# A change to a kernel

A Trainium2 kernel in Tile for eight cores. Each change is traced through the code before it is run; then its result is given, and at the end why.

## The inputs

From the reference program:

~~~python
kernel_name = 'mk_seq_postln_d2_jaxref_r8_374d21'
~~~

The reference program's inputs, by name, type and shape, before any split over the cores:

~~~text
L0_attn_x: bfloat16 [32, 256, 128]
L0_attn_W_qkv: bfloat16 [384, 128]
L0_attn_b_qkv: bfloat16 [384]
L0_attn_W_out: bfloat16 [128, 128]
L0_attn_b_out: bfloat16 [128]
L0_ffn_gate_w: bfloat16 [8, 128]
L0_ffn_w1: bfloat16 [8, 128, 128]
L0_ffn_b1: bfloat16 [8, 128]
L0_ffn_w2: bfloat16 [8, 128, 128]
L0_ffn_b2: bfloat16 [8, 128]
L0_ffn_w3: bfloat16 [8, 128, 128]
L0_ffn_b3: bfloat16 [8, 128]
L0_ffn_sw1: bfloat16 [128, 128]
L0_ffn_sb1: bfloat16 [128]
L0_ffn_sw2: bfloat16 [128, 128]
L0_ffn_sb2: bfloat16 [128]
L0_ffn_sw3: bfloat16 [128, 128]
L0_ffn_sb3: bfloat16 [128]
L1_attn_w_qkv: bfloat16 [128, 384]
L1_attn_b_qkv: bfloat16 [384]
L1_attn_w_out: bfloat16 [128, 128]
L1_attn_b_out: bfloat16 [128]
L1_attn_w_gate: bfloat16 [128, 128]
L1_attn_b_gate: bfloat16 [128]
L1_attn_pos_bias: bfloat16 [44, 16]
L1_ffn_gate_w: bfloat16 [8, 128]
L1_ffn_expert_w: bfloat16 [8, 128, 128]
~~~

## The kernel

This version passes the check below. Parts that the changes do not touch are left out, as marked.

~~~python
import numpy as np
import ml_dtypes
import concourse.bass as bass
import concourse.tile as tile
from concourse import mybir
F32 = mybir.dt.float32
BF = mybir.dt.bfloat16
OP = mybir.AluOpType
ACTF = mybir.ActivationFunctionType
AX = mybir.AxisListType
EPS = 1e-5
SLOTS = [4, 3, 2, 1, 0, 8, 6, 16, 12, 32, 24, 64, 48, 128, 96, 192]
PAD = 192
SHIFT, LIM, LOW, TB = (8.0, 20.0), (88.0, 100.0), (24.0, 50.0), 40.0
def input_shard_spec():
    return {"L0_attn_x": (("core_a", "core_b", "hbm"), None, None)}
def _bf(a):
    return np.asarray(a, np.float32).astype(ml_dtypes.bfloat16)
def _host_consts():
    h = np.arange(16)
    slopes = 2.0 ** (-h / 2.0)
    i = np.arange(128)
    T = np.exp(-slopes[None, :, None] * np.abs(i[:, None, None] - i[None, None, :]))
# ... lines 24 to 27 left out
    sel = np.zeros((128, 8, 128))
# ... lines 29 to 31 left out
    lo, hi = n < 128, n >= 128
# ... lines 33 to 48 left out
    rows = np.zeros((4, 8, 2, 4, 2, 256))
    rows[:, :, 0] = augq[:, None, 8:16, None, None].transpose(0, 2, 1, 3, 4, 5).reshape(4, 8, 1, 1, 256)
    rows[:, :, 1] = augk[:, :, 8:16].transpose(1, 2, 0, 3)[:, :, :, None]
    spread = np.zeros((128, 128))
    spread[np.arange(32), np.arange(32) // 8 * 32 + 8 + np.arange(32) % 8] = 1.0
    c = np.concatenate([ident, bones, spread, sel.reshape(128, 1024)], axis=1)
    return _bf(c), _bf(T.reshape(128, 2048)), np.eye(128, dtype=np.float32), _bf(rows.reshape(32, 4096)), np.concatenate([np.abs(i[:, None, None] + np.array([0, 128])[None, :, None] - n[None, None, :]).astype(np.float32).reshape(128, 512), np.tile(-slopes * np.sqrt(8.0), (128, 1)).astype(np.float32)], axis=1)
C_ID, C_BO, C_SP, C_SEL, C_END = 0, 128, 144, 272, 1296
def kernel(tc, ins, outs):
# ... lines 58 to 63 left out
    d_D = nc.inline_tensor(hD, name="kc_dist")
    d_R = nc.inline_tensor(hR, name="kc_rows")
    V, S, P, G = nc.vector, nc.scalar, nc.tensor, nc.gpsimd
    from contextlib import ExitStack
    st = ExitStack()
    with st:
        cp = st.enter_context(tc.sbuf_pool(name="const", bufs=1))
        wp = st.enter_context(tc.sbuf_pool(name="work", bufs=2))
        ps = st.enter_context(tc.psum_pool(name="ps", bufs=1))
        dp = st.enter_context(tc.tile_pool(name="dr", bufs=1, space=bass.MemoryType.DRAM))
        def in_order(i):
            tc.stamp_issue_order_token(i.ins, "act_table")
        BUFS = {"ma": 1, "mb": 1, "s2": 2, "o": 2}
        def bank(tag, shape, dt=F32):
            return ps.tile(shape, dt, tag=tag, bufs=BUFS[tag], name=tag)
        stA = cp.tile([128, 128], BF, name="stA")
        stB = cp.tile([128, 128], BF, name="stB")
        wqe = cp.tile([128, 2, 2, 4, 32], BF, name="wqe")
        stE = cp.tile([128, 128], BF, name="stE")
        V.memset(stE[:], 0.0)
        G.memset(wqe[:], 0.0)
        kM = wp.tile([128, 4, 2, 4, 256], BF, tag="prod", bufs=1, name="kM")
        q_AB = wp.tile([128, 2, 2, 2, 256], BF, tag="xsq0", bufs=1, name="q_AB")
        q_A, q_B = q_AB[:, 0], q_AB[:, 1]
        q_C = wp.tile([128, 4, 2, 256], BF, tag="xsq1", bufs=1, name="q_C")
        V.memset(kM[:, 0:1], 0.0)
        V.memset(kM[:, 1:2], 0.0)
        V.memset(stA[:], 0.0)
        V.memset(stB[:], 0.0)
        G.memset(kM[:, 2:4], 0.0)
        G.memset(q_B[:], 0.0)
        x_sb = cp.tile([128, 8, 128], BF, name="x_sb")
        xv = ins["L0_attn_x"].rearrange("b (t p) c -> p (b t) c", p=128)
        cc_t = cp.tile([128, C_END], BF, name="cc_t")
        wq_sb = cp.tile([128, 3, 128], BF, name="wq_sb")
        bqkv = ins["L0_attn_b_qkv"]
        b1qkv = ins["L1_attn_b_qkv"]
        LD = nc.sync.dma_start
        sp_order = tc.manual_schedule(engines={mybir.EngineType.SP, mybir.EngineType.Pool, mybir.EngineType.PE, mybir.EngineType.DVE})
        sp_order.__enter__()
        LD(out=wq_sb[:], in_=ins["L0_attn_W_qkv"].rearrange("(k p) i -> p k i", p=128))
        S.dma_start(out=cc_t[:, 0:C_SEL], in_=d_c[:, 0:C_SEL])
        dR = d_R.rearrange("(j r) (k g i m) -> j r k g i m", j=4, k=2, g=4, i=2)
        rt = cp.tile([32, 2, 2, 512], BF, name="rt")
        S.dma_start(out=rt[:], in_=d_R.rearrange("r (k g m) -> r k g m", k=2, g=4)[:, :, 0:2])
        LD(out=x_sb[:, 0:4, :], in_=xv[:, 0:4, :])
        LD(out=stE[4:12, :].rearrange("g (j r) -> g j r", j=4)[:, :, 0:8], in_=bqkv[0:256].rearrange("(g j d) -> g j d", g=8, j=4))
        LD(out=stE[2:4, :], in_=bqkv[0:256].rearrange("(k c) -> k c", k=2))
        LD(out=stE[0:1, :], in_=ins["L0_attn_b_out"][:].unsqueeze(0))
        LD(out=stE[1:2, :], in_=bqkv[256:384].unsqueeze(0))
        LD(out=cc_t[:, C_SEL:C_END], in_=d_c[:, C_SEL:C_END])
        T_sb = cp.tile([128, 16, 128], BF, name="T_sb")
        LD(out=T_sb[:, 0:4], in_=d_T[:, 0:512].rearrange("p (h n) -> p h n", h=4))
        LD(out=x_sb[:, 4:8, :], in_=xv[:, 4:8, :])
        for j in range(4):
            LD(out=q_B[32 * j + 8:32 * j + 16], in_=dR[j][:, 0, 2:4])
        for j in range(4):
            LD(out=kM[32 * j + 8:32 * j + 16, 2:4, :, j, :], in_=dR[j][:, 1, 2:4])
        LD(out=T_sb[:, 4:16], in_=d_T[:, 512:2048].rearrange("p (h n) -> p h n", h=12))
        idf = cp.tile([128, 128], F32, name="idf")
        w1_sb = cp.tile([128, 9, 128], BF, name="w1_sb")
        w3_sb = cp.tile([128, 9, 128], BF, name="w3_sb")
        w2_sb = cp.tile([128, 9, 128], BF, name="w2_sb")
        b2a = cp.tile([128, 128], BF, name="b2a")
        pbb = cp.tile([128, 44, 16], BF, name="pbb")
        wqkv1 = cp.tile([128, 384], BF, name="wqkv1")
        wg1 = cp.tile([128, 128], BF, name="wg1")
        wo1 = cp.tile([128, 128], BF, name="wo1")
        ew_sb = cp.tile([128, 8, 128], BF, name="ew_sb")
        vpad = dp.tile([4, PAD + 256, 128], BF, name="vpad")
        cdr = dp.tile([4, 8, 256], BF, name="cdr")
        zt = cp.tile([96, 256], BF, name="zt")
        wo_sb = cp.tile([128, 128], BF, name="wo_sb")
        mhalf = cp.tile([128, 4], F32, name="mhalf")
        def mid_loads():
            LD(out=wo_sb[:], in_=ins["L0_attn_W_out"][:, :])
            LD(out=pbb[:].rearrange("p a h -> p (a h)"), in_=ins["L1_attn_pos_bias"].rearrange("a h -> (a h)").partition_broadcast(128))
            for j in range(4):
                LD(out=q_C[32 * j + 8:32 * j + 16], in_=dR[j][:, 0])
        def late_loads():
            LD(out=stA[2:3, :], in_=ins["L1_attn_b_out"][:].unsqueeze(0))
            LD(out=stA[3:4, :].rearrange("o (d h) -> o d h", d=8), in_=b1qkv[256:384].rearrange("(h d) -> d h", h=16).unsqueeze(0), allow_slow_non_contiguous=True)
            for nm, r, k in [("L0_ffn_b1", 0, 8), ("L0_ffn_sb1", 8, 1), ("L0_ffn_b3", 9, 8), ("L0_ffn_sb3", 17, 1), ("L0_ffn_gate_w", 18, 8), ("L1_ffn_gate_w", 26, 8)]:
                LD(out=stB[r:r + k, :], in_=ins[nm][:].unsqueeze(0) if k == 1 else ins[nm][:, :])
            LD(out=stB[34:36, :], in_=b1qkv[0:256].rearrange("(k c) -> k c", k=2))
            LD(out=stB[36:37, :].rearrange("o (d h) -> o d h", d=8), in_=ins["L1_attn_b_gate"][:].rearrange("(h d) -> d h", h=16).unsqueeze(0), allow_slow_non_contiguous=True)
            G.memset(mhalf[:], -0.5)
            LD(out=idf[:], in_=d_I[:, :])
        def weight_loads():
            G.memset(b2a[:], 0.0)
            for t, a, b in ((w1_sb, "L0_ffn_w1", "L0_ffn_sw1"), (w3_sb, "L0_ffn_w3", "L0_ffn_sw3"), (w2_sb, "L0_ffn_w2", "L0_ffn_sw2")):
                LD(out=t[:, 8, :], in_=ins[b][:, :])
                LD(out=t[:, 0:8, :], in_=ins[a].rearrange("e d i -> d e i"))
            LD(out=b2a[0:8, :], in_=ins["L0_ffn_b2"][:, :])
            LD(out=b2a[8:9, :], in_=ins["L0_ffn_sb2"][:].unsqueeze(0))
            LD(out=wqkv1[:], in_=ins["L1_attn_w_qkv"][:, :])
            LD(out=wg1[:], in_=ins["L1_attn_w_gate"][:, :])
            wov = ins["L1_attn_w_out"].rearrange("(h d) o -> d h o", h=16)
            for d in range(8):
                LD(out=wo1[16 * d:16 * d + 16, :], in_=wov[d])
            LD(out=ew_sb[:], in_=ins["L1_ffn_expert_w"].rearrange("e d c -> d e c"))
            G.memset(zt[:], 0.0)
            for b in range(4):
                LD(out=vpad[b, 0:PAD, :].rearrange("(p r) c -> p (r c)", p=96), in_=zt[:])
        ident = cc_t[:, C_ID:C_ID + 128]
        bones = cc_t[:, C_BO:C_BO + 16]
        sel = cc_t[:, C_SEL:C_SEL + 1024].rearrange("p (e m) -> p e m", e=8)
        pw = bank("ma", [128, 3, 128], BF)
        for k in range(3):
            P.transpose(pw[:, k, :], wq_sb[:, k, :], ident)
        for k in range(2):
            V.tensor_copy(out=wqe[:, k, :, :, 0:8], in_=pw[:, k, 0:64].rearrange("p (g j d) -> p g j d", g=2, j=4))
        wqT = cp.tile([128, 3, 128], BF, name="wqT")
        S.copy(wqT[:], pw[:])
        wvT = wqT[:, 2, :]
        xT = cp.tile([128, 1024], BF, name="xT")
        def load_xT(hf):
            px = bank("ma" if hf else "mb", [128, 4, 128], BF)
            for t in range(4):
                P.transpose(px[:, t, :], x_sb[:, 4 * hf + t, :], ident)
            yield
            V.tensor_copy(out=xT[:, hf * 512:(hf + 1) * 512], in_=px[:].rearrange("p t c -> p (t c)"))
        colA = cp.tile([128, 16], F32, name="colA")
        def bias_mm(dst, row, start, stop=False, lo=0, hi=128):
            P.matmul(dst, lhsT=sel[:, row, :], rhs=(stE if row < 2 else stA)[:, lo:hi], start=start, stop=stop, skip_group_check=True)
        colB = cp.tile([128, 40], F32, name="colB")
        gTb = cp.tile([128, 8], BF, name="gTb")
        bgh = cp.tile([128, 1], F32, name="bgh")
        woT = cp.tile([128, 128], BF, name="woT")
        def woT_prep():
            p3 = bank("mb", [128, 128], BF)
            P.transpose(p3[:], wo_sb[:], ident)
            yield
            V.tensor_copy(out=woT[:], in_=p3[:])
        def late_prep():
            p2 = bank("mb", [128, 128], BF)
            P.transpose(p2[:], stB[:], ident)
            yield
            V.tensor_copy(out=colB[:], in_=p2[:, 0:40])
            V.tensor_copy(out=gTb[:], in_=p2[:, 18:26])
            V.tensor_scalar(out=bgh[:], in0=colB[:, 36:37], scalar1=0.5, scalar2=None, op0=OP.mult)
        va = cp.tile([128, 8, 16, 9], BF, name="va")
        G.memset(va[:, :, :, 8:9], 1.0)
        G.memset(q_C[:], 0.0)
        def proj_v(hf):
            t = 4 * hf
            pv = bank("ma", [128, 4, 128])
            for u in range(4):
                if u == 2:
                    yield
                P.matmul(pv[:, u, :], lhsT=xT[:, (t + u) * 128:(t + u + 1) * 128], rhs=wvT, start=True, stop=False, skip_group_check=True)
                bias_mm(pv[:, u, :], 1, False, True)
            yield
            V.tensor_copy(out=va[:, t:t + 4, :, 0:8], in_=pv[:].rearrange("p t (h d) -> p t h d", h=16))
        PQ = {}
        def aug_rows(g):
            if g == 0:
                t = bank("s2", [128, 2, 512])
                PQ[g] = [t[:, 0], t[:, 1]]
            else:
                PQ[g] = [bank("ma", [128, 512])[:], bank("mb", [128, 512])[:]]
            for k in range(2):
                P.matmul(PQ[g][k], lhsT=cc_t[0:32, C_SP:C_SP + 128], rhs=rt[:, k, g], start=True, stop=False)
        def proj_qk(g):
            for k in range(2):
                P.matmul(PQ[g][k], lhsT=wqe[:, k, g, :, :].rearrange("p j r -> p (j r)"), rhs=xT[:, 0:512], start=False, stop=True)
            V.tensor_scalar(out=q_A[:, g].rearrange("p b n -> p (b n)"), in0=PQ[g][0], scalar1=colA[:, 4 + g:5 + g], scalar2=None, op0=OP.add)
            for j in range(4):
                r = slice(32 * j, 32 * j + 32)
                src, dst, bias = PQ[g][1][r, :].rearrange("p (b n) -> p b n", b=2), kM[r, g, :, j, :], colA[r, 8 + g:9 + g]
                if g == 0 and j < 2:
                    S.activation(out=dst, in_=src, func=ACTF.Identity, bias=bias)
                else:
                    V.tensor_scalar(out=dst, in0=src, scalar1=bias, scalar2=None, op0=OP.add)
                if j != 3:
                    yield
        qk_dr = dp.tile([2, 128, 2, 2, 256], BF, name="qk_dr")
        SQ = []
        DK = [None, None]
        def dense_qk(hf, ks=(0, 1)):
            if 0 in ks:
                DK[hf] = wp.tile([128, 2, 512], BF, tag="dk", bufs=1, name="dk")
            dk = DK[hf]
            for k in ks:
                pq = bank("ma" if hf else "o", [128, 512])[:]
                P.matmul(pq, lhsT=wqT[:, k, :], rhs=xT[:, hf * 512:(hf + 1) * 512], start=True, stop=True)
                if hf == 0:
                    S.activation(out=dk[:, k, :], in_=pq, func=ACTF.Identity, bias=colA[:, 2 + k:3 + k])
                else:
                    yield
                    V.tensor_scalar(out=dk[:, k, :], in0=pq, scalar1=colA[:, 2 + k:3 + k], scalar2=None, op0=OP.add)
            LD(out=qk_dr[hf].rearrange("c k i n -> c k (i n)"), in_=dk[:])
            if hf == 0:
                SQ.append(wp.tile([128, 2, 3, 512], BF, tag="cB", bufs=2, name="sq"))
            G.tensor_tensor(out=SQ[0][:, hf, 0:2], in0=dk[:], in1=dk[:], op=OP.mult)
            G.tensor_tensor(out=SQ[0][:, hf, 2], in0=dk[:, 0], in1=dk[:, 1], op=OP.mult)
            for j in range(4):
                src = qsrc(hf, j)
                if hf == 0:
                    LD(out=q_B[32 * j:32 * j + 8], in_=src[:, 0, 2:4])
                    for i in range(2):
                        LD(out=kM[32 * j:32 * j + 8, 2:4, i, j, :], in_=src[:, 1, 2:4, i])
                else:
                    LD(out=q_C[32 * j:32 * j + 8], in_=src[:, 0])
        def qsrc(hf, j):
            return qk_dr[hf].rearrange("(g j d) k i n -> j d k g i n", g=4, j=4)[j]
        def next_keys(i):
            for j in range(4):
                LD(out=kM[32 * j:32 * j + 8, :, i, j, :], in_=qsrc(1, j)[:, 1, :, i])
        def q_of(g, b):
            return q_C[:, g, b - 2] if b >= 2 else (q_A[:, g, b] if g < 2 else q_B[:, g - 2, b])
        flag = cp.tile([1, 1], mybir.dt.int32, name="flag")
        mask = cp.tile([128, 1], mybir.dt.int32, name="mask")
        ones16 = cp.tile([16, 128], BF, name="ones16")
        G.memset(ones16[:], 1.0)
        lims = cp.tile([16, 2], F32, name="lims")
        nbones = cp.tile([128, 16], BF, name="nbones")
        G.tensor_scalar(out=nbones[:], in0=bones, scalar1=-1.0, scalar2=None, op0=OP.mult)
        for sl_, w in ((slice(0, 16), 1), (slice(0, 2), 0)):
            G.memset(lims[sl_, 0:1], 8.0 * LIM[w] ** 2)
            G.memset(lims[sl_, 1:2], 8.0 ** 0.5 * LOW[w])
        at_all = cp.tile([128, 4, 2, 128], BF, name="at_all")
        G.memset(at_all[:], 0.0)
        def bound():
            sq = SQ[0]
            n2 = bank("mb", [128, 8, 3, 16])
            for u in range(8):
                for k in range(3):
                    P.matmul(n2[:, u, k, :], lhsT=sq[:, u // 4, k, (u % 4) * 128:(u % 4) * 128 + 128], rhs=nbones[:] if k == 2 else bones, start=True, stop=True)
            yield
            m2 = wp.tile([128, 3, 16], BF, tag="m2", bufs=1, name="m2")
            V.tensor_reduce(out=m2[:], in_=n2[:].rearrange("p u k h -> p k h u"), axis=AX.X, op=OP.max)
            yield
            pt = bank("mb", [16, 3, 128], BF)
            for k in range(3):
                P.transpose(pt[:, k, :], m2[:, k, :], ident)
            yield
            mm = wp.tile([16, 3], F32, tag="mm", bufs=1, name="mm")
            V.tensor_reduce(out=mm[:], in_=pt[:], axis=AX.X, op=OP.max)
            ok = wp.tile([16, 1], BF, tag="ok", bufs=1, name="ok")
            V.tensor_scalar(out=ok[:], in0=mm[:, 0:1], scalar1=mm[:, 1:2], scalar2=lims[:, 0:1], op0=OP.mult, op1=OP.is_le)
            V.scalar_tensor_tensor(out=ok[:], in0=mm[:, 2:3], scalar=lims[:, 1:2], in1=ok[:], op0=OP.is_le, op1=OP.mult)
            yield
            pc = bank("mb", [128, 1])
            P.matmul(pc[:], lhsT=ones16[:], rhs=ok[:], start=True, stop=True)
            yield
            V.tensor_scalar(out=flag[:], in0=pc[0:1, :], scalar1=15.5, scalar2=None, op0=OP.is_le)
            V.tensor_scalar(out=mask[:], in0=pc[:], scalar1=15.5, scalar2=None, op0=OP.is_ge)
            yield
        def slow_attn():
            r8 = float(8 ** 0.5)
            unsafe = nc.values_load(flag[0:1, 0:1], min_val=0, max_val=1)
            with tc.If(unsafe != 0):
                qkx = wp.tile([8, 2, 2, 256], BF, tag="vs", bufs=6, name="qkx")
                fb = wp.tile([128, 2048], F32, tag="cB", bufs=2, name="fb")
                hb = wp.tile([128, 2048], BF, tag="vs", bufs=6, name="hb")
# ... lines 320 to 354 left out
        x1 = cp.tile([128, 8, 128], F32, name="x1")
        def layer_norm(z, dst, nt, eng, sfx=""):
            stt = wp.tile([128, nt, 6], F32, tag="bnst" + sfx, bufs=1, name="bnst")
            mv = wp.tile([128, nt, 2], F32, tag="bnmv" + sfx, bufs=1, name="bnmv")
            rs = wp.tile([128, nt], F32, tag="rs" + sfx, bufs=1, name="rs")
# ... lines 360 to 366 left out
            if "S" in eng:
                nm = wp.tile([128, nt], F32, tag="nm" + sfx, bufs=1, name="nm")
                V.scalar_tensor_tensor(out=nm[:], in0=mv[:, :, 0], scalar=-1.0, in1=rs[:], op0=OP.mult, op1=OP.mult)
            for t in range(nt):
                if eng[t % len(eng)] == "V":
                    V.tensor_scalar(out=dst[:, t, :], in0=z[:, t, :], scalar1=mv[:, t, 0:1], scalar2=rs[:, t:t + 1], op0=OP.subtract, op1=OP.mult)
                else:
                    S.activation(out=dst[:, t, :], in_=z[:, t, :], func=ACTF.Identity, scale=rs[:, t:t + 1], bias=nm[:, t:t + 1])
            yield
        seqg = [(0, 0), (1, 0), (0, 1), (1, 1), (0, 2), (0, 3), (1, 2), (1, 3)] + [(b, g) for b in (2, 3) for g in range(4)]
        pairs = [(b, g, pr) for b, g in seqg for pr in range(2)]
        sq, o_seq = {}, {}
        def scores(n):
            if n >= len(pairs):
                return
            b, g, pr = pairs[n]
            s = sq[n] = bank("s2", [128, 2, 2, 256])
            for mb in range(2):
                for jj in range(2):
                    P.matmul(s[:, jj, mb, :], lhsT=kM[:, g, b % 2, 2 * pr + jj, mb * 128:mb * 128 + 128], rhs=q_of(g, b), start=True, stop=True)
        def values(b, h, o, p):
            for jj in range(2):
                for nb in range(2):
                    for mb in range(2):
                        P.matmul(o[:, nb, h + jj, :], lhsT=p[:, jj, mb, nb * 128:nb * 128 + 128], rhs=va[:, 2 * b + mb, h + jj, :], start=(mb == 0), stop=(mb == 1))
        def attn0_run(hook):
            for n, (b, g, pr) in enumerate(pairs):
                if b not in o_seq:
                    o_seq[b] = bank("o", [128, 2, 16, 9])
                o, s = o_seq[b], sq.pop(n)
                p = wp.tile([128, 2, 2, 256], BF, tag="p", bufs=4, name="p")
                in_order(S.activation(out=p[:], in_=s[:], func=ACTF.Exp, scale=float(8 ** -0.5)))
                h = 4 * g + 2 * pr
                diag = bass.AP(tensor=p[:].tensor, offset=p[:].offset, ap=[p[:].ap[0], [512, 2], [384, 2], [1, 128]])
                V.tensor_tensor(out=diag, in0=diag, in1=T_sb[:, h:h + 2, :].unsqueeze(2).to_broadcast([128, 2, 2, 128]), op=OP.mult)
                scores(n + 2)
                if n:
                    values(*prev)
                prev = (b, h, o, p)
                hook(n)
            values(*prev)
        def attn0_fin(b):
            mt = ("ma", "mb")[b % 2]
            o = o_seq[b]
            r = wp.tile([128, 2, 16], F32, tag="rec", name="rec")
            V.reciprocal(out=r[:], in_=o[:, :, :, 8])
            at = wp.tile([128, 2, 16, 8], BF, tag="at", name="at")
            V.tensor_tensor(out=at[:], in0=o[:, :, :, 0:8], in1=r[:].unsqueeze(3).to_broadcast([128, 2, 16, 8]), op=OP.mult)
            yield
            V.copy_predicated(out=at_all[:, b].rearrange("p t c -> p (t c)"), mask=mask[:].to_broadcast([128, 256]), data=at[:].rearrange("p t h d -> p (t h d)"))
            pt = bank(mt, [128, 2, 128], BF)
            for t in range(2):
                P.transpose(pt[:, t, :], at_all[:, b, t], ident)
            yield
            aT = wp.tile([128, 2, 128], BF, tag="aT", name="aT")
            V.tensor_copy(out=aT[:], in_=pt[:])
            py = bank(mt, [128, 2, 128])
            for t in range(2):
                P.matmul(py[:, t, :], lhsT=aT[:, t, :], rhs=woT[:], start=True, stop=False, skip_group_check=True)
                bias_mm(py[:, t, :], 0, False)
                P.matmul(py[:, t, :], lhsT=ident, rhs=x_sb[:, 2 * b + t, :], start=False, stop=True, skip_group_check=True)
                yield
            ln = layer_norm(py[:], x1[:, 2 * b:2 * b + 2, :], 2, "SV", str(b % 2))
            next(ln)
            yield
            yield
            next(ln)
            yield
        cTs = [cp.tile([128, 512], BF, name=f"cT{h}") for h in range(2)]
        def prep_cT():
            for h in range(2):
                G.memset(cTs[h][:], 0.0)
                G.memset(cTs[h][0:9, :], 1.0)
        def xpose32(src, nt, mt, sfx):
            px = bank(mt, [128, nt, 128])
            for t in range(nt):
                P.transpose(px[:, t, :], src[:, t, :], idf[:])
            xf = wp.tile([128, nt * 128], F32, tag="xf" + sfx, bufs=1, name="xf")
            S.copy(xf[:], px[:].rearrange("p t c -> p (t c)"))
            xh = wp.tile([128, nt * 128], BF, tag="xh" + sfx, bufs=1, name="xh")
            S.copy(xh[:], px[:].rearrange("p t c -> p (t c)"))
            return xh, xf
        def router(l, nt, xh, xf, mt, sfx, res):
            def wt(nm, shape, dt=F32):
                return wp.tile(shape, dt, tag=nm + sfx, bufs=1, name=nm)
# ... lines 452 to 496 left out
        def c_rows(b, c, mt):
            hf, i = divmod(b, 2)
            pc = bank(mt, [8, 2, 128], BF)
            for t in range(2):
                P.transpose(pc[:, t, :], c[:, t, :], ident)
            yield
            cT, cB, sl_ = cTs[hf], CB[hf], slice(256 * i, 256 * i + 256)
            V.tensor_copy(out=cT[0:8, sl_], in_=pc[:].rearrange("p t c -> p (t c)"))
            nc.sync.dma_start(out=cdr[b], in_=cT[0:8, sl_])
            nc.sync.dma_start(out=cB[:, :, sl_], in_=cdr[b].partition_broadcast(128))
            yield
        def run(g):
            for _ in g:
                pass
        x2 = cp.tile([128, 8, 128], F32, name="x2")
        XB, CB, Y0 = [None, None], [None, None], [None, None]
        def ffn0_pre(b):
            hf, i = divmod(b, 2)
            mt, sfx = ("ma", "mb")[i], "f%d" % i
            if i == 0:
                XB[hf] = wp.tile([128, 512], BF, tag="xb%d" % hf, bufs=1, name="xb")
                CB[hf] = wp.tile([128, 8, 512], BF, tag="cB", bufs=2, name="cB")
            px = bank(mt, [128, 2, 128])
            for t in range(2):
                P.transpose(px[:, t, :], x1[:, 2 * b + t, :], idf[:])
            yield
            xh = XB[hf][:, 256 * i:256 * i + 256]
            (S.copy if b == 3 else V.tensor_copy)(xh, px[:].rearrange("p t c -> p (t c)"))
            xl = wp.tile([128, 256], BF, tag="xl" + sfx, bufs=1, name="xl")
            V.tensor_tensor(out=xl[:], in0=px[:].rearrange("p t c -> p (t c)"), in1=xh, op=OP.subtract)
            res = ["tanh"] if b >= 2 else []
            yield from router(0, 2, xh, xl[:], mt, sfx, res)
            yield from c_rows(b, res[0], mt)
        def ffn0(hf, lo, hi):
            xb1, cT, cB = XB[hf], cTs[hf], CB[hf]
            if lo == 0:
                Y0[hf] = bank("o", [128, 4, 128])
            y = Y0[hf]
            order = [8] + list(range(8))
            for i in range(lo, hi):
                e = order[i]
                hh = bank("s2", [128, 2, 512])
                P.matmul(hh[:, 0], lhsT=w1_sb[:, e, :], rhs=xb1[:], start=True, stop=True)
                P.matmul(hh[:, 1], lhsT=w3_sb[:, e, :], rhs=xb1[:], start=True, stop=True)
                sl = wp.tile([128, 512], BF, tag="sl", bufs=4, name="sl")
                in_order(S.activation(out=sl[:], in_=hh[:, 0], func=ACTF.Silu, bias=colB[:, e:e + 1]))
                gg = wp.tile([128, 512], BF, tag="gg", bufs=8, name="gg")
                h3 = wp.tile([128, 512], BF, tag="h3", bufs=3, name="h3")
                S.activation(out=h3[:], in_=hh[:, 1], func=ACTF.Identity, bias=colB[:, 9 + e:10 + e])
                V.tensor_tensor(out=gg[:], in0=h3[:], in1=sl[:], op=OP.mult)
                if e < 8:
                    (G if i in (1, 3, 5, 7) else V).tensor_tensor(out=gg[:], in0=gg[:], in1=cB[:, e, :], op=OP.mult)
                for t in range(4):
                    P.matmul(y[:, t, :], lhsT=gg[:, t * 128:(t + 1) * 128], rhs=w2_sb[:, e, :], start=(i == 0 and t == 0), stop=False, skip_group_check=True)
                if i == 1:
                    for t in range(4):
                        P.matmul(y[:, t, :], lhsT=cT[:, t * 128:(t + 1) * 128], rhs=b2a[:], start=False, stop=False, skip_group_check=True)
                if i == 3:
                    for t in range(4):
                        P.matmul(y[:, t, :], lhsT=idf[:], rhs=x1[:, 4 * hf + t, :], start=False, stop=False, skip_group_check=True)
        def ffn0_ln(hf):
            yield from layer_norm(Y0[hf][:], x2[:, 4 * hf:4 * hf + 4, :], 4, "SV", "y")
        Mb = cp.tile([128, 17, 16], BF, name="Mb")
        Wb = cp.tile([128, 17, 16], BF, name="Wb")
        wgp = cp.tile([128, 8, 16], BF, name="wgp")
        wvp = cp.tile([128, 8, 16], BF, name="wvp")
        wo1h = cp.tile([128, 128], BF, name="wo1h")
        ewT = cp.tile([128, 8, 128], BF, name="ewT")
        def l1_prep():
            pv_, tmp = pbb[:], cp.tile([128, 17, 16], F32, name="ptmp")
            wf = cp.tile([128, 17, 16], F32, name="wf")
            df = cp.tile([128, 44, 16], F32, name="df")
            one = [(slice(3, 4), slice(1, 2)), (slice(1, 2), slice(3, 4)), (slice(6, 15, 2), slice(7, 24, 4)), (slice(15, 16), slice(27, 28))]
            two = [(slice(2, 3), slice(5, 6), slice(2, 3)), (slice(0, 1), slice(9, 10), slice(6, 7)), (slice(5, 14, 2), slice(13, 30, 4), slice(10, 27, 4))]
            zt2 = cp.tile([128, 2, 16], F32, name="zt2")
            def far(a):
                return a[:, 32:44, :].rearrange("p (j u) h -> p h j u", u=4)[:, :, :, 1:4]
            def fold(src, dst, op):
                for s_, t_ in one:
                    G.tensor_copy(out=dst[:, s_, :], in_=src[:, t_, :])
                for s_, t_, u_ in two:
                    V.tensor_tensor(out=dst[:, s_, :], in0=src[:, t_, :], in1=src[:, u_, :], op=op)
                yield
                V.tensor_reduce(out=dst[:, 4, :], in_=src.rearrange("p (j u) h -> p h j u", u=4)[:, :, :, 0], axis=AX.X, op=op)
                yield
                V.tensor_reduce(out=zt2[:, 0, :], in_=far(src), axis=AX.XY, op=op)
                V.tensor_reduce(out=zt2[:, 1, :], in_=src[:, 30:32, :].rearrange("p i h -> p h i"), axis=AX.X, op=op)
                V.tensor_tensor(out=dst[:, 16, :], in0=zt2[:, 0, :], in1=zt2[:, 1, :], op=op)
                yield
            yield from fold(pv_, tmp[:], OP.max)
            G.memset(df[:], 0.0)
            for s_, t_, u_ in two:
                for w_ in (t_, u_):
                    G.tensor_tensor(out=df[:, w_, :], in0=pv_[:, w_, :], in1=tmp[:, s_, :], op=OP.subtract)
            G.tensor_tensor(out=df[:, 0:41:4, :], in0=pv_[:, 0:41:4, :], in1=tmp[:, 4:5, :].to_broadcast([128, 11, 16]), op=OP.subtract)
            G.tensor_tensor(out=df[:, 30:32, :], in0=pv_[:, 30:32, :], in1=tmp[:, 16:17, :].to_broadcast([128, 2, 16]), op=OP.subtract)
            for j in range(3):
                sl3 = slice(33 + 4 * j, 36 + 4 * j)
                G.tensor_tensor(out=df[:, sl3, :], in0=pv_[:, sl3, :], in1=tmp[:, 16:17, :].to_broadcast([128, 3, 16]), op=OP.subtract)
            yield
            yield
            in_order(S.activation(out=df[:], in_=df[:], func=ACTF.Exp))
            yield
            yield from fold(df[:], wf[:], OP.add)
            yield
            G.tensor_copy(out=wgp[:], in_=wg1[:].rearrange("p (h d) -> p d h", h=16))
            G.tensor_copy(out=wvp[:], in_=wqkv1[:, 256:384].rearrange("p (h d) -> p d h", h=16))
            G.tensor_scalar(out=wo1h[:], in0=wo1[:], scalar1=0.5, scalar2=None, op0=OP.mult)
            G.tensor_copy(out=Mb[:], in_=tmp[:])
            G.tensor_copy(out=Wb[:], in_=wf[:])
            yield
        def ew_prep():
            for q in range(2):
                pe = bank("mb", [128, 4, 128], BF)
                for e in range(4):
                    P.transpose(pe[:, e, :], ew_sb[:, 4 * q + e, :], ident)
                S.copy(ewT[:, 4 * q:4 * q + 4, :], pe[:])
                yield
        kp = [cp.tile([128, 2, PAD + 256], BF, name=f"kp{i}") for i in range(2)]
# ... lines 616 to 618 left out
        GA = [None, None]
        def attn1_pre(hf):
# ... lines 621 to 623 left out
            x2T = wp.tile([128, 512], BF, tag="x2T", name="x2T")
# ... lines 625 to 630 left out
            v1 = wp.tile([128, 4, 128], BF, tag="v1", name="v1")
            S.copy(v1[:], pv[:])
            vs = [wp.tile([128, 16, 128], BF, tag="vs", bufs=6, name="vs") for _ in range(4)]
# ... lines 634 to 649 left out
            q1 = wp.tile([128, 2, 256], BF, tag="q1", name="q1")
# ... lines 651 to 655 left out
            prod = wp.tile([128, 16, 2, 256], BF, tag="prod", bufs=1, name="prod")
            kt = kp[hf]
            def pr_mul(eng, s_, n):
                step = 0 if n == 1 else SLOTS[s_] - SLOTS[s_ + 1]
                w = PAD + 256
                k_ap = bass.AP(tensor=kt[:].tensor, offset=kt[:, :, PAD - SLOTS[s_]:].offset, ap=[kt[:].ap[0], [step, n], [w, 2], [1, 256]])
                eng.tensor_tensor(out=prod[:, s_:s_ + n], in0=q1[:].unsqueeze(1).to_broadcast([128, n, 2, 256]), in1=k_ap, op=OP.mult)
# ... lines 663 to 671 left out
        TG = [None, None]
        def gate1(hf):
            pg = bank("ma", [128, 512])
            P.matmul(pg[:], lhsT=wgp[:].rearrange("p d h -> p (d h)"), rhs=A1[hf][2][:], start=True, stop=True)
            TG[hf] = wp.tile([128, 512], BF, tag="tg", name="tg")
            S.activation(out=TG[hf][:], in_=pg[:], func=ACTF.Tanh, scale=0.5, bias=bgh[:])
            yield
        every = cp.tile([128, 4, 8, 256], BF, name="every")
        OF = [cp.tile([128, 2, 128], BF, name=f"of{q}") for q in range(4)]
        def late(q):
# ... lines 682 to 684 left out
            def wt(nm, shape, dt=F32):
                return wp.tile(shape, dt, tag=nm + sfx, bufs=1, name=nm)
# ... lines 687 to 710 left out
            for t in range(2):
                u = 2 * i + t
                pvt = wp.tile([128, 16, 8, 16], BF, tag="pvt", bufs=2, name="pvt")
# ... lines 714 to 736 left out
            for w in range(2):
# ... lines 738 to 741 left out
                cB = wp.tile([128, 4, 256], BF, tag="cBl", bufs=2, name="cBl")
# ... lines 743 to 745 left out
            for e in (4, 5, 6, 7, 0, 1, 2, 3):
                for t in range(2):
                    P.matmul(y[:, t, :], lhsT=xs[:, e, t:256:2], rhs=ewT[:, e, :], start=False, stop=(e == 3), skip_group_check=True)
            yield
            yield from layer_norm(y[:], OF[q], 2, "SV", sfx)
        def gather_all():
            ov = out.rearrange("(r q) n c -> q r (n c)", q=4)
            with tc.collective(replica_groups=[list(range(8))], shared_outs=[every[:]], sems=4) as cc:
                for q in range(4):
                    cc.remote_dma_broadcast_einops(every[:, q], OF[q][:].rearrange("p t c -> p (t c)"), remote_sem=cc.sems[q], repeat="R p f -> S p R f")
                for q in range(4):
                    cc.wait_inc(cc.sems[q], 16, acquire=[every[:, q]])
                    nc.sync.dma_start(out=ov[q].rearrange("r (p f) -> p r f", p=128), in_=every[:, q])
        def merge(jobs):
            done, active, steps = set(), {}, {}
            while len(done) < len(jobs):
                for nm, mk, after in jobs:
                    if nm in done:
                        continue
                    if nm not in active:
                        if not all(a in done or (k and steps.get(a, 0) >= k) for a, k in after):
                            continue
                        active[nm] = mk()
                    steps[nm] = steps.get(nm, 0) + 1
                    try:
                        next(active[nm])
                    except StopIteration:
                        done.add(nm)
        def seq(*gs):
            for g in gs:
                yield from g
        def ffn0_steps(hf):
            for e in range(9):
                ffn0(hf, e, e + 1)
                yield
        fin = [seq(attn0_fin(b), ffn0_pre(b)) for b in range(4)]
        l1p = l1_prep()
        def once(f):
            f()
            yield
        aug_rows(0)
        run(load_xT(0))
        pst = bank("o", [128, 128], BF)
        P.transpose(pst[:], stE[:], ident)
        S.copy(colA[:], pst[:, 0:16])
        run(proj_qk(0))
        run(dense_qk(0))
        mid_loads()
        scores(0)
        scores(1)
        aug_rows(1)
        g1 = proj_qk(1)
        next(g1)
        chains = [(0, g1), (1, load_xT(1)), (3, dense_qk(1)), (5, once(late_loads)), (10, once(lambda: next_keys(0))), (14, once(lambda: next_keys(1))), (14, once(weight_loads)), (6, proj_v(1)), (7, once(prep_cT)), (8, bound()),
                  (9, woT_prep()), (14, once(slow_attn)), (14, fin[0]), (17, fin[1]), (15, late_prep()), (26, fin[2])]
        l1_at = (6, 7, 8, 9, 20, 21)
        def hook(n):
            if n in l1_at:
                next(l1p)
            for s_, g in chains:
                if s_ <= n:
                    next(g, None)
        run(proj_v(0))
        attn0_run(hook)
        run(l1p)
        sp_order.__exit__(None, None, None)
        with tc.high_priority():
            merge([("c%d" % i, (lambda g=g: g), ()) for i, (_, g) in enumerate(chains)] + [("fin3", lambda: fin[3], ())])
        merge([
            ("f0", lambda: ffn0_steps(0), ()),
            ("ew", lambda: ew_prep(), (("f0", 0),)),
            ("f1", lambda: ffn0_steps(1), (("f0", 0),)),
            ("a0", lambda: seq(ffn0_ln(0), attn1_pre(0)), (("f0", 0),)),
            ("g0", lambda: gate1(0), (("a0", 0), ("f1", 0))),
            ("s0", lambda: late(0), (("g0", 0),)),
            ("a1", lambda: seq(ffn0_ln(1), attn1_pre(1), gate1(1)), (("f1", 0),)),
            ("s1", lambda: late(1), (("s0", 3),)),
            ("s2", lambda: late(2), (("a1", 0), ("s1", 7))),
            ("s3", lambda: late(3), (("a1", 0), ("s2", 3))),
        ])
        gather_all()
~~~

## The check

Each version is built for the chip and then run in the instruction-level simulator with its race detector on. The run must end, and the outputs must be finite and agree with the reference within bounds. A version can fail by a data race, a semaphore race, a deadlock, NaN or inf, wrong values, a read of memory that it has not written, or a refusal by the build. The simulator fills memory that was never written with NaN and refuses most reads of bytes that still belong to an earlier tile. Tile gives a tile its slot at its first write; tiles of one tag take their slots in the order in which the code first writes them, while other ready work may be reordered; a deadlock over slots is found when the kernel is built.

## Change 1, to the kernel above

~~~diff
--- before.py
+++ after.py
@@ -78,20 +78,22 @@
             return ps.tile(shape, dt, tag=tag, bufs=BUFS[tag], name=tag)
         stA = cp.tile([128, 128], BF, name="stA")
         stB = cp.tile([128, 128], BF, name="stB")
-        wqe = cp.tile([128, 2, 2, 4, 32], BF, name="wqe")
+        wqe = cp.tile([128, 2, 4, 4, 32], BF, name="wqe")
         stE = cp.tile([128, 128], BF, name="stE")
-        V.memset(stE[:], 0.0)
+        stO = cp.tile([128, 128], BF, name="stO")
+        zw = cp.tile([128, 512], BF, name="zw")
+        V.memset(zw[:], 0.0)
+        G.memset(stE[:], 0.0)
         G.memset(wqe[:], 0.0)
+        G.memset(stO[:], 0.0)
         kM = wp.tile([128, 4, 2, 4, 256], BF, tag="prod", bufs=1, name="kM")
-        q_AB = wp.tile([128, 2, 2, 2, 256], BF, tag="xsq0", bufs=1, name="q_AB")
-        q_A, q_B = q_AB[:, 0], q_AB[:, 1]
+        q_A = wp.tile([128, 4, 2, 256], BF, tag="xsq0", bufs=1, name="q_A")
         q_C = wp.tile([128, 4, 2, 256], BF, tag="xsq1", bufs=1, name="q_C")
         V.memset(kM[:, 0:1], 0.0)
-        V.memset(kM[:, 1:2], 0.0)
-        V.memset(stA[:], 0.0)
-        V.memset(stB[:], 0.0)
-        G.memset(kM[:, 2:4], 0.0)
-        G.memset(q_B[:], 0.0)
+        G.memset(kM[:, 1:2], 0.0)
+        V.memset(kM[:, 2:4], 0.0)
+        G.memset(stA[:], 0.0)
+        G.memset(stB[:], 0.0)
         x_sb = cp.tile([128, 8, 128], BF, name="x_sb")
         xv = ins["L0_attn_x"].rearrange("b (t p) c -> p (b t) c", p=128)
         cc_t = cp.tile([128, C_END], BF, name="cc_t")
@@ -104,21 +106,17 @@
         LD(out=wq_sb[:], in_=ins["L0_attn_W_qkv"].rearrange("(k p) i -> p k i", p=128))
         S.dma_start(out=cc_t[:, 0:C_SEL], in_=d_c[:, 0:C_SEL])
         dR = d_R.rearrange("(j r) (k g i m) -> j r k g i m", j=4, k=2, g=4, i=2)
-        rt = cp.tile([32, 2, 2, 512], BF, name="rt")
-        S.dma_start(out=rt[:], in_=d_R.rearrange("r (k g m) -> r k g m", k=2, g=4)[:, :, 0:2])
+        rt = cp.tile([32, 2, 4, 256], BF, name="rt")
+        S.dma_start(out=rt[:].rearrange("r k g m -> r (k g) m"), in_=d_R.rearrange("r (k i m) -> r k i m", k=8, i=2)[:, :, 0])
         LD(out=x_sb[:, 0:4, :], in_=xv[:, 0:4, :])
         LD(out=stE[4:12, :].rearrange("g (j r) -> g j r", j=4)[:, :, 0:8], in_=bqkv[0:256].rearrange("(g j d) -> g j d", g=8, j=4))
         LD(out=stE[2:4, :], in_=bqkv[0:256].rearrange("(k c) -> k c", k=2))
-        LD(out=stE[0:1, :], in_=ins["L0_attn_b_out"][:].unsqueeze(0))
-        LD(out=stE[1:2, :], in_=bqkv[256:384].unsqueeze(0))
         LD(out=cc_t[:, C_SEL:C_END], in_=d_c[:, C_SEL:C_END])
         T_sb = cp.tile([128, 16, 128], BF, name="T_sb")
         LD(out=T_sb[:, 0:4], in_=d_T[:, 0:512].rearrange("p (h n) -> p h n", h=4))
+        LD(out=stO[1:2, :], in_=bqkv[256:384].unsqueeze(0))
+        LD(out=stO[0:1, :], in_=ins["L0_attn_b_out"][:].unsqueeze(0))
         LD(out=x_sb[:, 4:8, :], in_=xv[:, 4:8, :])
-        for j in range(4):
-            LD(out=q_B[32 * j + 8:32 * j + 16], in_=dR[j][:, 0, 2:4])
-        for j in range(4):
-            LD(out=kM[32 * j + 8:32 * j + 16, 2:4, :, j, :], in_=dR[j][:, 1, 2:4])
         LD(out=T_sb[:, 4:16], in_=d_T[:, 512:2048].rearrange("p (h n) -> p h n", h=12))
         idf = cp.tile([128, 128], F32, name="idf")
         w1_sb = cp.tile([128, 9, 128], BF, name="w1_sb")
@@ -168,11 +166,16 @@
         ident = cc_t[:, C_ID:C_ID + 128]
         bones = cc_t[:, C_BO:C_BO + 16]
         sel = cc_t[:, C_SEL:C_SEL + 1024].rearrange("p (e m) -> p e m", e=8)
+        def warm(n):
+            t = bank("s2", [128, 2, 512])
+            for i in range(n):
+                P.matmul(t[:, i % 2], lhsT=zw[:, 0:128], rhs=zw[:], start=True, stop=True)
+        warm(5)
         pw = bank("ma", [128, 3, 128], BF)
         for k in range(3):
             P.transpose(pw[:, k, :], wq_sb[:, k, :], ident)
         for k in range(2):
-            V.tensor_copy(out=wqe[:, k, :, :, 0:8], in_=pw[:, k, 0:64].rearrange("p (g j d) -> p g j d", g=2, j=4))
+            V.tensor_copy(out=wqe[:, k, :, :, 0:8], in_=pw[:, k, :].rearrange("p (g j d) -> p g j d", g=4, j=4))
         wqT = cp.tile([128, 3, 128], BF, name="wqT")
         S.copy(wqT[:], pw[:])
         wvT = wqT[:, 2, :]
@@ -185,7 +188,7 @@
             V.tensor_copy(out=xT[:, hf * 512:(hf + 1) * 512], in_=px[:].rearrange("p t c -> p (t c)"))
         colA = cp.tile([128, 16], F32, name="colA")
         def bias_mm(dst, row, start, stop=False, lo=0, hi=128):
-            P.matmul(dst, lhsT=sel[:, row, :], rhs=(stE if row < 2 else stA)[:, lo:hi], start=start, stop=stop, skip_group_check=True)
+            P.matmul(dst, lhsT=sel[:, row, :], rhs=(stO if row < 2 else stA)[:, lo:hi], start=start, stop=stop, skip_group_check=True)
         colB = cp.tile([128, 40], F32, name="colB")
         gTb = cp.tile([128, 8], BF, name="gTb")
         bgh = cp.tile([128, 1], F32, name="bgh")
@@ -204,10 +207,9 @@
             V.tensor_scalar(out=bgh[:], in0=colB[:, 36:37], scalar1=0.5, scalar2=None, op0=OP.mult)
         va = cp.tile([128, 8, 16, 9], BF, name="va")
         G.memset(va[:, :, :, 8:9], 1.0)
-        G.memset(q_C[:], 0.0)
         def proj_v(hf):
             t = 4 * hf
-            pv = bank("ma", [128, 4, 128])
+            pv = bank("ma" if hf else "o", [128, 4, 128])
             for u in range(4):
                 if u == 2:
                     yield
@@ -215,63 +217,53 @@
                 bias_mm(pv[:, u, :], 1, False, True)
             yield
             V.tensor_copy(out=va[:, t:t + 4, :, 0:8], in_=pv[:].rearrange("p t (h d) -> p t h d", h=16))
-        PQ = {}
-        def aug_rows(g):
+        PQ, KS = {}, {}
+        def proj(g, k):
             if g == 0:
-                t = bank("s2", [128, 2, 512])
-                PQ[g] = [t[:, 0], t[:, 1]]
+                PQ[0] = PQ.get(0) or bank("s2", [128, 2, 512])
+                t = PQ[0][:, k]
             else:
-                PQ[g] = [bank("ma", [128, 512])[:], bank("mb", [128, 512])[:]]
-            for k in range(2):
-                P.matmul(PQ[g][k], lhsT=cc_t[0:32, C_SP:C_SP + 128], rhs=rt[:, k, g], start=True, stop=False)
-        def proj_qk(g):
-            for k in range(2):
-                P.matmul(PQ[g][k], lhsT=wqe[:, k, g, :, :].rearrange("p j r -> p (j r)"), rhs=xT[:, 0:512], start=False, stop=True)
-            V.tensor_scalar(out=q_A[:, g].rearrange("p b n -> p (b n)"), in0=PQ[g][0], scalar1=colA[:, 4 + g:5 + g], scalar2=None, op0=OP.add)
-            for j in range(4):
-                r = slice(32 * j, 32 * j + 32)
-                src, dst, bias = PQ[g][1][r, :].rearrange("p (b n) -> p b n", b=2), kM[r, g, :, j, :], colA[r, 8 + g:9 + g]
-                if g == 0 and j < 2:
-                    S.activation(out=dst, in_=src, func=ACTF.Identity, bias=bias)
-                else:
-                    V.tensor_scalar(out=dst, in0=src, scalar1=bias, scalar2=None, op0=OP.add)
-                if j != 3:
-                    yield
+                t = PQ[g, k] = bank("mb" if k or g == 3 else "ma", [128, 512])[:]
+            PQ[g, k] = t
+            P.matmul(t, lhsT=wqe[:, k, g, :, :].rearrange("p j r -> p (j r)"), rhs=xT[:, 0:512], start=True, stop=False)
+            P.matmul(t, lhsT=cc_t[0:32, C_SP:C_SP + 128], rhs=rt[:, k, g].unsqueeze(1).to_broadcast([32, 2, 256]), start=False, stop=True)
+        def put_q(g):
+            V.tensor_scalar(out=q_A[:, g].rearrange("p b n -> p (b n)"), in0=PQ[g, 0], scalar1=colA[:, 4 + g:5 + g], scalar2=None, op0=OP.add)
+        def put_k(g):
+            KS[g] = wp.tile([128, 2, 256], BF, tag="sl", bufs=4, name="ks")
+            V.tensor_scalar(out=KS[g][:].rearrange("p b n -> p (b n)"), in0=PQ[g, 1], scalar1=colA[:, 8 + g:9 + g], scalar2=None, op0=OP.add)
+            if g > 1:
+                for j in range(4):
+                    LD(out=kM[32 * j:32 * j + 32, g, :, j, :], in_=KS[g][32 * j:32 * j + 32])
+        def spread_k(eng, g, j):
+            eng.tensor_copy(out=kM[32 * j:32 * j + 32, g, :, j, :], in_=KS[g][32 * j:32 * j + 32])
         qk_dr = dp.tile([2, 128, 2, 2, 256], BF, name="qk_dr")
         SQ = []
         DK = [None, None]
-        def dense_qk(hf, ks=(0, 1)):
-            if 0 in ks:
-                DK[hf] = wp.tile([128, 2, 512], BF, tag="dk", bufs=1, name="dk")
+        def dense_mm(hf, k):
+            PQ["d", hf, k] = t = bank("mb" if k or not hf else "ma", [128, 512])
+            P.matmul(t[:], lhsT=wqT[:, k, :], rhs=xT[:, hf * 512:(hf + 1) * 512], start=True, stop=True)
+        def dense_put(hf, k):
+            if DK[hf] is None:
+                DK[hf] = wp.tile([128, 2, 512], BF, tag="dk", bufs=2, name="dk")
+            if not SQ:
+                SQ.append(wp.tile([128, 2, 3, 512], BF, tag="cB", bufs=2, name="sq"))
             dk = DK[hf]
-            for k in ks:
-                pq = bank("ma" if hf else "o", [128, 512])[:]
-                P.matmul(pq, lhsT=wqT[:, k, :], rhs=xT[:, hf * 512:(hf + 1) * 512], start=True, stop=True)
-                if hf == 0:
-                    S.activation(out=dk[:, k, :], in_=pq, func=ACTF.Identity, bias=colA[:, 2 + k:3 + k])
-                else:
-                    yield
-                    V.tensor_scalar(out=dk[:, k, :], in0=pq, scalar1=colA[:, 2 + k:3 + k], scalar2=None, op0=OP.add)
-            LD(out=qk_dr[hf].rearrange("c k i n -> c k (i n)"), in_=dk[:])
-            if hf == 0:
-                SQ.append(wp.tile([128, 2, 3, 512], BF, tag="cB", bufs=2, name="sq"))
-            G.tensor_tensor(out=SQ[0][:, hf, 0:2], in0=dk[:], in1=dk[:], op=OP.mult)
-            G.tensor_tensor(out=SQ[0][:, hf, 2], in0=dk[:, 0], in1=dk[:, 1], op=OP.mult)
+            V.tensor_scalar(out=dk[:, k, :], in0=PQ["d", hf, k][:], scalar1=colA[:, 2 + k:3 + k], scalar2=None, op0=OP.add)
+            LD(out=qk_dr[hf, :, k].rearrange("c i n -> c (i n)"), in_=dk[:, k])
+            G.tensor_tensor(out=SQ[0][:, hf, k], in0=dk[:, k], in1=dk[:, k], op=OP.mult)
+        def dense_cross(hf):
+            V.tensor_tensor(out=SQ[0][:, hf, 2], in0=DK[hf][:, 0], in1=DK[hf][:, 1], op=OP.mult)
+        def load_qC():
             for j in range(4):
-                src = qsrc(hf, j)
-                if hf == 0:
-                    LD(out=q_B[32 * j:32 * j + 8], in_=src[:, 0, 2:4])
-                    for i in range(2):
-                        LD(out=kM[32 * j:32 * j + 8, 2:4, i, j, :], in_=src[:, 1, 2:4, i])
-                else:
-                    LD(out=q_C[32 * j:32 * j + 8], in_=src[:, 0])
+                LD(out=q_C[32 * j:32 * j + 8], in_=qsrc(1, j)[:, 0])
         def qsrc(hf, j):
             return qk_dr[hf].rearrange("(g j d) k i n -> j d k g i n", g=4, j=4)[j]
         def next_keys(i):
             for j in range(4):
                 LD(out=kM[32 * j:32 * j + 8, :, i, j, :], in_=qsrc(1, j)[:, 1, :, i])
         def q_of(g, b):
-            return q_C[:, g, b - 2] if b >= 2 else (q_A[:, g, b] if g < 2 else q_B[:, g - 2, b])
+            return q_C[:, g, b - 2] if b >= 2 else q_A[:, g, b]
         flag = cp.tile([1, 1], mybir.dt.int32, name="flag")
         mask = cp.tile([128, 1], mybir.dt.int32, name="mask")
         ones16 = cp.tile([16, 128], BF, name="ones16")
@@ -405,14 +397,15 @@
                 prev = (b, h, o, p)
                 hook(n)
             values(*prev)
-        def attn0_fin(b):
+        def attn0_fin(b, idle=0):
             mt = ("ma", "mb")[b % 2]
             o = o_seq[b]
             r = wp.tile([128, 2, 16], F32, tag="rec", name="rec")
             V.reciprocal(out=r[:], in_=o[:, :, :, 8])
             at = wp.tile([128, 2, 16, 8], BF, tag="at", name="at")
             V.tensor_tensor(out=at[:], in0=o[:, :, :, 0:8], in1=r[:].unsqueeze(3).to_broadcast([128, 2, 16, 8]), op=OP.mult)
-            yield
+            for _ in range(1 + idle):
+                yield
             V.copy_predicated(out=at_all[:, b].rearrange("p t c -> p (t c)"), mask=mask[:].to_broadcast([128, 256]), data=at[:].rearrange("p t h d -> p (t h d)"))
             pt = bank(mt, [128, 2, 128], BF)
             for t in range(2):
@@ -778,26 +771,67 @@
             for e in range(9):
                 ffn0(hf, e, e + 1)
                 yield
-        fin = [seq(attn0_fin(b), ffn0_pre(b)) for b in range(4)]
+        fin = [seq(attn0_fin(b, (3, 6, 0, 0)[b]), ffn0_pre(b)) for b in range(4)]
         l1p = l1_prep()
+        closed = set()
+        def then_mark(k):
+            yield from fin[k]
+            closed.add(k)
+        def once_marked(k, g):
+            while k not in closed:
+                yield
+            yield from g
         def once(f):
             f()
             yield
-        aug_rows(0)
-        run(load_xT(0))
+        load0 = load_xT(0)
+        next(load0)
         pst = bank("o", [128, 128], BF)
         P.transpose(pst[:], stE[:], ident)
         S.copy(colA[:], pst[:, 0:16])
-        run(proj_qk(0))
-        run(dense_qk(0))
+        run(load0)
+        warm(2)
+        proj(0, 0)
+        proj(0, 1)
+        for i in range(2):
+            for j in range(2):
+                r = slice(32 * j, 32 * j + 32)
+                S.activation(out=kM[r, 0, i, j, :], in_=PQ[0, 1][r, 256 * i:256 * i + 256], func=ACTF.Identity, bias=colA[r, 8:9])
+        put_q(0)
+        put_k(0)
+        for j in (2, 3):
+            spread_k(V, 0, j)
+        proj(1, 1)
+        proj(1, 0)
+        G.memset(q_C[:], 0.0)
         mid_loads()
+        run(proj_v(0))
         scores(0)
         scores(1)
-        aug_rows(1)
-        g1 = proj_qk(1)
-        next(g1)
-        chains = [(0, g1), (1, load_xT(1)), (3, dense_qk(1)), (5, once(late_loads)), (10, once(lambda: next_keys(0))), (14, once(lambda: next_keys(1))), (14, once(weight_loads)), (6, proj_v(1)), (7, once(prep_cT)), (8, bound()),
-                  (9, woT_prep()), (14, once(slow_attn)), (14, fin[0]), (17, fin[1]), (15, late_prep()), (26, fin[2])]
+        put_k(1)
+        for j in range(4):
+            spread_k((V, V, G, G)[j], 1, j)
+        def opening():
+            for fs in (
+                (lambda: put_q(1), lambda: proj(2, 1)),
+                (lambda: put_k(2), lambda: proj(2, 0)),
+                (lambda: put_q(2), lambda: proj(3, 1)),
+                (lambda: put_k(3), lambda: next(load1)),
+                (lambda: next(load1, None), lambda: proj(3, 0)),
+                (lambda: put_q(3), lambda: dense_mm(1, 0)),
+                (lambda: dense_put(1, 0), lambda: dense_mm(1, 1), load_qC),
+                (lambda: dense_put(1, 1), lambda: dense_mm(0, 0)),
+                (lambda: dense_put(0, 0), lambda: dense_cross(1)),
+                (lambda: dense_mm(0, 1),),
+                (lambda: dense_put(0, 1),),
+                (lambda: dense_cross(0),),
+            ):
+                for f in fs:
+                    f()
+                yield
+        load1 = load_xT(1)
+        chains = [(0, opening()), (5, once(late_loads)), (10, once(lambda: next_keys(0))), (14, once(lambda: next_keys(1))), (14, once(weight_loads)), (8, proj_v(1)), (8, once(prep_cT)), (12, bound()),
+                  (11, woT_prep()), (18, once(slow_attn)), (14, then_mark(0)), (14, then_mark(1)), (19, late_prep()), (26, once_marked(0, fin[2]))]
         l1_at = (6, 7, 8, 9, 20, 21)
         def hook(n):
             if n in l1_at:
@@ -805,12 +839,11 @@
             for s_, g in chains:
                 if s_ <= n:
                     next(g, None)
-        run(proj_v(0))
         attn0_run(hook)
         run(l1p)
         sp_order.__exit__(None, None, None)
         with tc.high_priority():
-            merge([("c%d" % i, (lambda g=g: g), ()) for i, (_, g) in enumerate(chains)] + [("fin3", lambda: fin[3], ())])
+            merge([("c%d" % i, (lambda g=g: g), ()) for i, (_, g) in enumerate(chains)] + [("fin3", lambda: once_marked(1, fin[3]), ())])
         merge([
             ("f0", lambda: ffn0_steps(0), ()),
             ("ew", lambda: ew_prep(), (("f0", 0),)),
~~~

### Trace

1. Hunks in order.
 - Head: `wqe` grows to four groups; `stO` and `zw` are new; `q_AB` becomes `q_A` [128,4,2,256] under tag `xsq0`; memsets move between V and G.
 - Loads: `rt` becomes [32,2,4,256]; the two bias rows move to `stO`; the `q_B` and `kM` row loads go.
 - `warm(n)` writes a tile of tag `s2`. The `wqe` copy takes all 128 columns. `bias_mm` reads `stO`.
 - `proj_v(0)` moves to tag `o`. `aug_rows`/`proj_qk` become `proj`, `put_q`, `put_k`, `spread_k` (tags `s2`, `ma`, `mb`, and `sl` for `KS`).
 - `dense_qk` splits into `dense_mm`, `dense_put`, `dense_cross`, `load_qC`; `dk` gets 2 bufs.
 - `attn0_fin` gets `idle` yields. The startup sequence, `chains` start numbers, `then_mark` and `once_marked` are new.

2. Constants and weights. `pw[:, k, :]` is 128 columns = 4·4·8, matching `wqe[:, k, :, :, 0:8]`; columns 8..31 come from `G.memset(wqe[:], 0.0)`. `rt` takes the i=0 copy of 8·256 columns of `d_R`. `_host_consts` broadcasts both the q and the k rows over i, so repeating that copy by `to_broadcast([32, 2, 256])` gives 512 moving columns, one bank. `stO` is zeroed by G, rows 0 and 1 are loaded, and `sel[:, row, :]` picks those same rows. `colA` columns 4..7 and 8..11 come from `stE[4:12]`, which is still loaded, so `colA[:, 8 + g:9 + g]` for g=3 is column 11, inside 16. `zw` is written by V before `warm` reads it.

3. Is each piece of `kM` written before its scores? All three memsets cover groups 0, 1 and 2..3. Group 0: ACT writes j=0,1 for both i, and V spreads j=2,3, before `scores(0)`. Group 1: `spread_k` on V,V,G,G before `scores(4)`, issued at n=2. Group 2: `put_k(2)` at n=1, DMA, `scores(8)` at n=6. Group 3: `put_k(3)` at n=3, `scores(10)` at n=8. `q_A` group 3 is written at n=5. Copies keep input and output on the same 32 partitions. The generated waits follow these traced accesses, so this closes.

4. `q_C` and the next keys. `G.memset(q_C[:], 0.0)` precedes `mid_loads()`, which fills rows 8..15 of each 32. At n=6 `dense_put(1, 0)` writes `qk_dr[1,:,0]` before `load_qC`; n=7 writes k=1. `next_keys(0)` at n=10 follows `scores(11)`, issued at n=9, the last of b=0. `next_keys(1)` at n=14 follows `scores(15)`, issued at n=13. `scores(16)`, at n=14, already has `q_C` and i=0.

5. Can `ma`, `mb`, `s2` or `o` close a cycle, PE and DVE being held in code order?
 - `mb`: `px`, `PQ[1,1]`, `PQ[2,1]`, `PQ[3,1]`, `PQ[3,0]`, dense (1,1), (0,0), (0,1). Each one's reader is traced before the next one's matmul: for example `put_k(3)` at n=3 precedes `proj(3, 0)` at n=4, and `put_q(3)` at n=5 precedes `dense_mm(1, 1)` at n=6.
 - At n=11 `woT_prep` transposes into `mb`. At n=12 `bound` is reached first and queues `n2` matmuls ahead of the `woT` copy. That copy needs only the earlier transpose, and no DVE instruction ahead of it needs `n2`, so PE waits and then goes on.
 - `ma`: `pw`, `PQ[1,0]`, `PQ[2,0]`, `px`, dense (1,0) read at n=6, `pv` at n=8.
 - `s2`: two warm tiles, `PQ[0]`, `scores(0)`, `scores(1)`; the last waits for readers of `PQ[0]`, all issued before. `o`: `pst`, `pv`, then `o_seq[0]`, `o_seq[1]`. No cycle shows.

6. Mask ordering. `bound` steps at n=12..17: `n2`, `m2`, `pt`, `mm`/`ok`, `pc`, then `flag` and `mask` at n=17. `slow_attn` runs at n=18, listed before `then_mark(0)`. With `idle` 3, `fin[0]` yields at 14, 15, 16, 17 and reaches `copy_predicated` at n=18, after both. With `idle` 6, `fin[1]` reaches it at n=21. The body of `slow_attn` is partly left out, and nothing here rests on it.

7. Start of the finishers: are the sums complete when they are read? The idle yields sit after the reads; the first `next` of `attn0_fin` runs `V.reciprocal(out=r[:], in_=o[:, :, :, 8])` and the multiply over all 16 heads. `attn0_run` issues `values(*prev)` at trip n for pair n−1, then `hook(n)`.
 - b=0: `seqg` places (0,3) at index 5, pairs 10 and 11; `values` for pair 11 is issued at n=12. `(14, then_mark(0))` starts at n=14, complete.
 - b=1: (1,2) is index 6, pairs 12 and 13; (1,3) is index 7, pairs 14 and 15. Pair 14 gets its values at n=15 and pair 15 at n=16.
 - `(14, then_mark(1))` makes its first `next` inside `hook(14)`, where the last issued is pair 13. The removed entry was `(17, fin[1])`, one trip past n=16.

8. Is there a guard that delays it? `then_mark(k)` is `yield from fin[k]` and only adds to `closed` at the end; the waiting loop is in `once_marked`, which wraps `fin[2]` and `fin[3]` only. `fin[1]` is `seq(attn0_fin(1, 6), ffn0_pre(1))`, with nothing before the reciprocal. No guard.

9. What those bytes hold. At hook(14) `o_seq[1]` has heads 0..11 (groups 0, 1, 2) in both nb halves. Heads 12..15, fp32 columns 108..143 and 252..287 of the tile, have no write traced before. With bufs 2, `o_seq[1]` takes a slot that `pst` or the `[128, 4, 128]` `pv` held, and its first write is at n=3, pair 2. So columns 108..143 and 252..287 belong either to that earlier tile or to nothing written by this one. Could the PE run ahead and fill them? The matmuls for pairs 14 and 15 are traced after the read, so dependency tracking makes them wait for it as a write after a read; DVE also keeps its code order. The read comes too early on every schedule. The later `start=True` writes do not repair `r` and `at`, already computed.

10. Remaining places. `late_prep` at n=19 uses `mb`, copied at n=20, before `fin[1]` takes `mb` at n=21. `fin[2]` waits for mark 0 and shares `ma` with `fin[0]`, serially; `fin[3]` waits for mark 1 and `mb`. `KS` uses all four `sl` slots and is released before the feed-forward layer. Growth is about 4.3 KiB per partition and the total cannot be formed from the printed lines.

11. Weighing. No cycle, unordered pair or illegal operand was found. The certain fault is the reciprocal for b=1 at hook(14), which reads head sums 12..15 before any write into them. The run should stop on that read of bytes the tile has not written; finite wrong values or NaN downstream would be a second symptom of the same fault. Forecast: failure by a read of unwritten or stale PSUM.

Verdict before the run: it reads memory that it has not written, or goes out of bounds (chance of passing: 3 in 100).

### Result

The version read memory that it had not written, or went out of bounds.

~~~text
concourse.bass_interp.WorkerFailure: Worker process crashed during simulation: 1 (exit code 1), 2 (exit code 1), 3 (exit code 1), 4 (exit code 1), 5 (exit code 1), 6 (exit code 1), 7 (exit code 1), 8 (exit code 1)
Worker 1 raised RuntimeError: Attempt to read data for psum tensor o_315 (id: 17) accessed memory that's potentially conflicting with
- o_251 (line 78, id: 9)
(The other workers' errors are in this exception's `raised`, and on stderr.)
~~~

## Trying a fix

Step 7 found this fault: the message's o_315 is likely `o_seq[1]`, read at `hook(14)` before heads 12..15 exist, and o_251, allocated at line 78, is likely the `[128, 4, 128]` `pv` that held its slot. The repair must restore start 17; cutting its idle count from 6 to 3 keeps `copy_predicated` at n=21.

~~~diff
--- before.py
+++ after.py
@@ -772,5 +772,5 @@
                 ffn0(hf, e, e + 1)
                 yield
-        fin = [seq(attn0_fin(b, (3, 6, 0, 0)[b]), ffn0_pre(b)) for b in range(4)]
+        fin = [seq(attn0_fin(b, (3, 3, 0, 0)[b]), ffn0_pre(b)) for b in range(4)]
         l1p = l1_prep()
         closed = set()
@@ -832,5 +832,5 @@
         load1 = load_xT(1)
         chains = [(0, opening()), (5, once(late_loads)), (10, once(lambda: next_keys(0))), (14, once(lambda: next_keys(1))), (14, once(weight_loads)), (8, proj_v(1)), (8, once(prep_cT)), (12, bound()),
-                  (11, woT_prep()), (18, once(slow_attn)), (14, then_mark(0)), (14, then_mark(1)), (19, late_prep()), (26, once_marked(0, fin[2]))]
+                  (11, woT_prep()), (18, once(slow_attn)), (14, then_mark(0)), (17, then_mark(1)), (19, late_prep()), (26, once_marked(0, fin[2]))]
         l1_at = (6, 7, 8, 9, 20, 21)
         def hook(n):
~~~

Pair 15 gets its values at n=16, so the reciprocal at n=17 finds all 16 heads. `o_seq[3]` is first written at n=25, after that read. Five steps from n=17 put the `mb` transposes at n=21 again, after `late_prep` copied at n=20. No tile is added. What remains is a second fault hidden by the early stop, in the left-out body of `slow_attn` or in the new Pool copies. A pass is likely. Chance of passing: 82 in 100.

The patched version passed the check.

The pass confirms the later start together with the shorter delay; neither edit ran alone, and the patched version was not run on a chip. The patch cures the fault, giving up b=1's start at n=14. The cause's "must restore start 17" is too strong: `values(*prev)` precedes `hook(n)`, so by the code 16 would also do. The other finishers start after their last values. The second fault the forecast feared did not appear.

## Why change 1 failed

The rule comes from the stated check: most reads of bytes that still belong to an earlier tile are refused, and the message shows that this one was. Before the change, the entry `(17, fin[1])` protected these lines.

A chip would be harmed: by the code, the group 3 matmuls come after the read and do not redo `r` or `at`, so whenever `mask` selects the fast path four heads of b=1 come from leftover sums (not run).

The trace in hindsight. The forecast before the first run was right. Steps 7 and 8 decided it and hold.

Recounted and agreeing: the columns in step 9, the `mask` and `copy_predicated` trips in step 6, and the 4.25 KiB behind step 10's "about 4.3".

Step 9 left open whether the bytes were stale or unwritten; the message settles that an earlier tile held them. The patched version runs without a deadlock, which supports step 5. Step 6 touches the partly omitted `slow_attn`, but the finding does not rest on it.

To carry over. When a change moves the trip at which a finisher starts in a software-pipelined loop, compare the finisher's first full read of the accumulator with the trip that issues its last accumulation. Delays placed after that read do not protect it, although they can order later steps, as the idle yields here do for `mask`.
